# A change to a kernel

A Trainium2 kernel in raw Bass. Each change is traced through the code before it is run; then its result is given, and at the end why.

## The inputs

The reference program's inputs, by name, type and shape:

~~~text
L0_attn_x: float32 [8, 512, 128]
L0_attn_w_qkv: float32 [128, 384]
L0_attn_w_out: float32 [128, 128]
L0_ffn_router_w: float32 [7, 128]
L0_ffn_w_gate: float32 [7, 128, 512]
L0_ffn_w_up: float32 [7, 128, 512]
L0_ffn_w_down: float32 [7, 512, 128]
L0_ffn_sw_gate: float32 [1, 128, 512]
L0_ffn_sw_up: float32 [1, 128, 512]
L0_ffn_sw_down: float32 [1, 512, 128]
L1_attn_W_qkv: float32 [384, 128]
L1_attn_W_out: float32 [128, 128]
L1_ffn_gate_W: float32 [128, 8]
L1_ffn_gate_b: float32 [8]
L1_ffn_W1: float32 [8, 128, 256]
L1_ffn_b1: float32 [8, 256]
L1_ffn_W2: float32 [8, 256, 128]
L1_ffn_b2: float32 [8, 128]
L1_ffn_ln_gamma: float32 [128]
L1_ffn_ln_beta: float32 [128]
~~~

## The kernel

This version passes the check below. Parts that the changes do not touch are left out, as marked.

~~~python
import struct
from contextlib import ExitStack
import concourse.bass as bass
from concourse import mybir
F32 = mybir.dt.float32
BF16 = mybir.dt.bfloat16
U32 = mybir.dt.uint32
I32 = mybir.dt.int32
ALU = mybir.AluOpType
ACT = mybir.ActivationFunctionType
AX = mybir.AxisListType
P = 128
D = 128
S = 512
B = 8
# ... lines 16 to 19 left out
NG = H // HG
# ... lines 21 to 138 left out
def attention(nc, X, const, w, scratch, causal, due=None, gate=None, routed=None):
    L = "c" if causal else "w"
# ... lines 141 to 143 left out
    R = 2 if causal else NT + 1
# ... lines 145 to 147 left out
    LATE = (0, 3) if causal else (2, 2, 2, 0)
# ... lines 149 to 152 left out
    NE = 2 * HG if causal else 10
    VC = 0 if causal else KC
    with nc.cleanup_on_exit(), ExitStack() as ctx:
        def sb(name, shape, dt=F32):
            return ctx.enter_context(nc.sbuf_tensor(L + name, shape, dt))
        def sem(name):
            return nc.alloc_semaphore(name=L + name)
        QS = sb("qs", [P, H, S], BF16)
        KS = sb("ks", [P, H, S], BF16)
        E = routed.E if causal else sb("e", [P, NE, 2 * S])
# ... lines 163 to 178 left out
        if not causal:
            M = sb("m", [P, 2, HG, NT, NT * DIL])
            MD = sb("md", [P, HG, NT, NT * DIL])
        NM = sb("nm", [P, 2, SHIFTS * HG, NT]) if causal else sb("nm", [P, SHIFTS * HG, NT])
# ... lines 183 to 196 left out
        BOTH = sb("both", [P, 2, S])
        ON = BOTH[:, 0, :].rearrange("p (t d) -> p t d", t=NT)
        OT = BOTH[:, 1, :]
        NONES = 2 * NG if causal else 1
        ST = ctx.enter_context(nc.psum_tensor(L + "st", [P, 2, 2 * S], F32))
        SM = ctx.enter_context(nc.psum_tensor(L + "sm", [P, 2, S], F32))
        OA = ctx.enter_context(nc.psum_tensor(L + "oa", [P, S], F32))
        MI = ctx.enter_context(nc.psum_tensor(L + "mi", [P, S], F32))
# ... lines 205 to 214 left out
        s_xt = sem("xt")
# ... lines 216 to 226 left out
        s_st = sem("st")
# ... lines 228 to 246 left out
        if causal:
            WG, WU, WD, XB, WS, YS, SOURCE, s_in = (routed.WG, routed.WU, routed.WD, routed.XB, routed.WS, routed.YS, routed.SOURCE,
# ... lines 249 to 251 left out
            UP = ST[:, :, :].rearrange("p i (w f) -> p i w f", w=2)
            TX, Y = OA[:, 0:P], MI[:, 0:D]
            s_out = [sem(f"out{q}") for q in range(RING0)]
            s_tx, s_rx, s_up, s_sg, s_h, s_y, s_ys = (sem(n) for n in ("stx", "srx", "sup", "ssg", "sh", "sy", "sys"))
            s_wg, s_wu = sem("swg"), sem("swu")
            def word(eng, at):
                return eng.value_load(routed.TAB[0:1, at:at + 1], min_val=0, max_val=(1 << 18) - 1)
            def expert(word, place):
                return (word >> (EBITS * (place + 2))) & (TOP - 1)
# ... lines 261 to 266 left out
        if gate:
# ... lines 268 to 275 left out
            s_gw = sem("gw")
# ... lines 277 to 296 left out
            marks = {}
# ... lines 298 to 305 left out
        def loaded(b):
            return 16 * (2 * SPLIT * (b + 1) + (0 if causal else b))
# ... lines 308 to 408 left out
        SEQ = {"block", "pow", "cast", "ones", "marks", "fill", "results", "early", "norm_stats", "norm_rows", "xT", "proj", "rot", "join", "part1", "left1", "part2", "left2",
# ... lines 410 to 451 left out
        def walk(eng, handlers):
            turn = -1
            for e in order:
                turn += e[0] in BANK
                if e[0] == "ready" and eng is nc.tensor:
# ... lines 457 to 461 left out
                    eng.wait_ge(s_ones, NONES)
# ... lines 463 to 465 left out
                if e[0] in BANK and eng is nc.tensor and turn and not own:
                    eng.wait_ge(*emptied(turn - 1))
                of = (e[1],) if e[0] in SEQ else (e[1], e[1] % NG, e[1] // NG)
# ... lines 469 to 481 left out
        def _(dve):
            def norm_stats(b, turn):
                if not due and b == 0:
                    dve.wait_ge(s_x, 16)
                if not due and b == 1:
                    dve.wait_ge(const["late"], 16 * LATER)
# ... lines 488 to 497 left out
            def norm_rows(b, turn):
# ... lines 499 to 502 left out
                if b:
                    dve.wait_ge(s_xt, b)
# ... lines 505 to 537 left out
            def smax(n, g, b, turn, j):
                hs, t = j // NT, j % NT
                dve.wait_ge(s_sm, SMU * n + j + 1)
                if causal:
# ... lines 542 to 545 left out
                    dve.tensor_reduce(NM[:, n % 2, first:first + heads, t], got, AX.X, ALU.max).then_inc(s_mx, 1)
# ... lines 547 to 552 left out
            def maxima(n, g, b, turn):
# ... lines 554 to 558 left out
                flat = M[:, n % 2, :, :, :].rearrange("p h t k -> p (h t) k")
# ... lines 560 to 566 left out
                dve.tensor_reduce(NM[:, NT * HG:(NT + 1) * HG, :], own, AX.X, ALU.max, negate=True).then_inc(s_mp, 1)
# ... lines 568 to 633 left out
            def routed_block(i, turn):
                if i + 1 < BLOCKS0:
# ... lines 636 to 639 left out
                    if j > 1:
                        dve.wait_ge(s_up, j - 1)
                    dve.tensor_copy(WS[:, j % 2, 1, :], WU[:, bass.ds(e * F0, F0)]).then_inc(s_wu, 1)
                if 0 <= i < BLOCKS0:
                    dve.wait_ge(s_sg, i + 1)
                    dve.tensor_tensor(SG[:, i % 2, :], SG[:, i % 2, :], UP[:, i % 2, 1, :], ALU.mult).then_inc(s_h, 1)
                if i > 0:
                    j = i - 1
                    dve.wait_ge(s_y, j + 1)
# ... lines 649 to 740 left out
        def _(pe):
# ... lines 742 to 760 left out
            def proj(b, turn, side):
                if not due and b == 0 and side == 0:
                    pe.wait_ge(s_w, 32)
                pe.wait_ge(s_xt, b + 1)
# ... lines 765 to 768 left out
            def rot(b, turn, side):
                pe.wait_ge(s_xt, b + 1)
# ... lines 771 to 773 left out
            def turn_rows(i):
# ... lines 775 to 777 left out
                pe.transpose(TX, XB[:, i % QUEUE0, 0:D], const["ident"]).then_inc(s_tx, 1)
            loaded_words = {}
            def routed_block(i, turn):
# ... lines 781 to 784 left out
                if 0 <= i < BLOCKS0:
                    pe.wait_ge(s_rx, i + 1)
                    if i > 1:
                        pe.wait_ge(s_h, i - 1)
# ... lines 789 to 793 left out
                    m.then_inc(s_up, 1)
                if i > 0:
                    j = i - 1
                    e = expert(loaded_words["now"], i % UN - 1)
                    pe.wait_ge(s_h, j + 1)
# ... lines 799 to 803 left out
                    m.then_inc(s_y, 1)
            def values(b, turn, which):
                pe.wait_ge(s_xt, b + 1)
# ... lines 807 to 813 left out
            def smax(n, g, b, turn, j):
                if j == 0:
                    pe.wait_ge(s_rd[g], loaded(b))
# ... lines 817 to 941 left out
            def g_count(q, turn):
                pe.wait_ge(s_r, marks["chosen", q])
# ... lines 944 to 948 left out
        def _(act):
# ... lines 950 to 953 left out
            def norm_rows(b, turn):
                if causal and b >= 2:
                    act.wait_ge(s_shift, b - 1)
                    act.wait_ge(s_xt, b)
# ... lines 958 to 985 left out
            def routed_block(i, turn):
                if i + 1 < BLOCKS0:
# ... lines 988 to 991 left out
                    if j > 1:
                        act.wait_ge(s_up, j - 1)
                    act.copy(WS[:, j % 2, 0, :], WG[:, bass.ds(e * F0, F0)]).then_inc(s_wg, 1)
                    act.wait_ge(s_tx, j + 1)
                    act.copy(RX[:, j % 2, :], TX).then_inc(s_rx, 1)
                if 0 <= i < BLOCKS0:
                    act.wait_ge(s_up, i + 1)
                    if i > 1:
                        act.wait_ge(s_y, i - 1)
                    act.activation(SG[:, i % 2, :], UP[:, i % 2, 0, :], ACT.Silu).then_inc(s_sg, 1)
# ... lines 1002 to 1047 left out
            def g_rows(b, turn):
                act.wait_ge(s_gsh, b + 1)
                room(act, b)
                for t in range(NT):
                    m = act.activation(ROWS[:, b % RING1 * NT + t, 0:D], X[:, b * NT + t, :], ACT.Identity,
                                       bias=gsh[:, b % 2, t:t + 1], scale=grs[:, b % 2, t:t + 1])
                m.then_inc(s_grow, 1)
                act.activation(ROWS[:, rows_of(b), IN_TOKEN].bitcast(U32), const["steps"][:, b * NT:(b + 1) * NT], ACT.Identity,
                               bias=const["row"]).then_inc(s_gtok, 1)
# ... lines 1057 to 1059 left out
            def g_soft(q, turn, part):
                if part == 0:
                    T = NT * (GROUPS[q][1] - GROUPS[q][0])
                    act.wait_ge(s_r, marks["less", q])
                    act.activation(route.V[:, 0:T, :], route.V[:, 0:T, :], ACT.Exp).then_inc(s_gex, 1)
            def finish(b, turn):
                act.wait_ge(s_r, marks["padded"])
                for e in range(1, NE1, 2):
                    at = act.value_load(route.PAD[0:1, 0, e:e + 1], min_val=0, max_val=TOP * CAP - P)
                    act.dma_start(gate.rounds[0][bass.ds(at, P)], gate.ZE[:, 0:IN_ROW]).then_inc(s_pad, 16)
            def g_put(q, turn):
                act.wait_ge(s_r, marks["chosen", q])
# ... lines 1072 to 1079 left out
        def _(pool):
# ... lines 1081 to 1118 left out
            def maxima(n, g, b, turn):
# ... lines 1120 to 1129 left out
                blocks = NM[:, 0:NT * HG, :].rearrange("p (w h) t -> p w (h t)", w=NT)
# ... lines 1131 to 1133 left out
                pool.tensor_tensor(LW[:, :, :], DIF[:, g, :].rearrange("p (a k) -> p a k", a=1).broadcast_to(wide),
                                   const["own"].rearrange("p (w a) -> p w a", a=1).broadcast_to(wide), ALU.mult).then_inc(s_mw, 1)
# ... lines 1136 to 1149 left out
            def fill(b, turn):
# ... lines 1151 to 1155 left out
                for val, c in layouts:
                    pool.memset(val[:, :, :, c + DH:c + OC], float(KINDS)).then_inc(s_init, 1)
            def ones(b, turn, which, g=0):
                if causal:
                    stack, value = (KS, MINUS_ONES) if which else (QS, 0.0)
                    words = stack[:, g * HG:(g + 1) * HG, :].rearrange("p h s -> p (h s)").bitcast(F32)
                    pool.memset(words, value).then_inc(s_ones, 1)
# ... lines 1163 to 1208 left out
            def loads(part, turn):
                if part == 0:
# ... lines 1211 to 1215 left out
                    pool.memset(gate.B2[:, :, :], 0.0).then_inc(s_gb2, 1)
# ... lines 1217 to 1232 left out
            def g_put(q, turn):
                pool.wait_ge(s_r, marks["placed", q])
# ... lines 1235 to 1251 left out
        def _(sp):
# ... lines 1253 to 1255 left out
            def parts_out(b, turn, side):
                if b:
                    sp.wait_ge(s_pt[side], NPT * (b + 1))
                if side == 0 and b >= 2:
                    for g in range(NG):
                        sp.wait_ge(s_rd[g], loaded(b - 2))
# ... lines 1262 to 1287 left out
            def routed_block(i, turn):
                if i > 0:
                    j = i - 1
                    sp.wait_ge(s_ys, j + 1)
                    sp.dma_start(routed.results[j * P:(j + 1) * P], YS[:, j % RING0, :]).then_inc(s_out[j % RING0], 16)
            def ones(b, turn, which, g=0):
# ... lines 1294 to 1297 left out
                ones_ = const["ones_b"][0:SPLIT, :].rearrange("p (a k) -> p a k", a=1).broadcast_to([SPLIT, H * S // P, P])
# ... lines 1299 to 1302 left out
                    sp.wait_ge(s_st, U * (n - NG + 1))
                sp.dma_start(QS[MR0:MR1, g * HG:(g + 1) * HG, :], MR[:, :]).then_inc(s_ml, 16)
                if not causal:
                    sp.dma_start(QS[DR0:DR0 + SPLIT, g * HG:(g + 1) * HG, :], MR[NT * SPLIT * HG:MROWS, :]).then_inc(s_ml, 16)
            def loads(part, turn):
                if part == 0:
                    sp.dma_start(gate.GW[:, :], gate.gate_w).then_inc(s_gload, 16)
# ... lines 1310 to 1317 stand in the diff
                    sp.wait_ge(s_gz, 3)
                    sp.dma_start(gate.rounds[0][SPARE * P:(SPARE + 1) * P], gate.ZE[:, 0:IN_ROW]).then_inc(s_gw, 16)
                    sp.dma_start(gate.rounds[1][SPARE * P:(SPARE + 1) * P], gate.ZE[:, :]).then_inc(s_gw, 16)
                if part == 2:
                    for side in range(2):
                        sp.wait_ge(s_pt[side], NPT * B)
                    sp.dma_start(gate.W2[:, :, :, :], gate.w2.rearrange("e (c h) d -> h e c d", h=P)).then_inc(s_gw, 16)
            def finish(b, turn):
                sp.wait_ge(s_r, marks["padded"])
                for e in range(0, NE1, 2):
                    at = sp.value_load(route.PAD[0:1, 0, e:e + 1], min_val=0, max_val=TOP * CAP - P)
                    sp.dma_start(gate.rounds[0][bass.ds(at, P)], gate.ZE[:, 0:IN_ROW]).then_inc(s_pad, 16)
                sp.wait_ge(s_gw, 16 * 7)
                for i in range(RING1):
                    sp.wait_ge(s_sc[i], 16 * NT * len(range(i, B, RING1)))
                sp.wait_ge(s_pad, 16 * NE1)
            walk(sp, dict(block=routed_block, parts_out=parts_out, ones=ones, stacks=stacks, rows=rows, loads=loads, finish=finish))
def constants():
# ... lines 1336 to 1340 left out
    marks = np.zeros((P, NT), np.float32)
    for i in range(SPLIT):
        marks[MR0 + i:MR0 + NT * SPLIT:SPLIT] = np.eye(NT)
    parts = {
# ... lines 1345 to 1350 left out
        "marks": marks,
# ... lines 1352 to 1361 left out
        "powers": np.tile(8.0 ** np.arange(6, dtype=np.float32), (P, 1)),
# ... lines 1363 to 1366 left out
    at, n = {}, 0
    for name, a in parts.items():
        at[name] = (n, n + a.shape[1])
        n += a.shape[1]
    return np.concatenate([a.astype(np.float32) for a in parts.values()], axis=1), at
def setup(nc, ctx, c_dram, at, x_dram, X, w0qkv, w0out, w1qkv, w1out, w1rot, s_late):
    def sb(name, shape, dt=F32):
        return ctx.enter_context(nc.sbuf_tensor(name, shape, dt))
    const = {}
    C = sb("const", [P, c_dram.shape[1]])
# ... lines 1377 to 1380 left out
    W1 = sb("w1t", [P, 3 * D])
# ... lines 1382 to 1388 left out
    def others(sp):
# ... lines 1390 to 1393 left out
        sp.dma_start(W1[:, :], w1qkv).then_inc(s_late, 16)
# ... lines 1395 to 1403 left out
    return const, {"qkv": W0, "out": WO0}, {"qkv": W1[:, :], "rot": WR1[:, :], "out": WO1[:, :]}
# ... lines 1405 to 1407 left out
NX0 = NE0 + 1
HB0 = F0 // P
NE1 = 8
F1 = 256
HB1 = F1 // P
ROUNDS = 2
BOOST = 0.5
TOP = 8
# ... lines 1416 to 1422 left out
BLOCKS1 = 40
USED1 = 39
LATER = 11
SOON1 = 4
# ... lines 1427 to 1429 left out
ROWS_PLAN = (("g_norm", 10), ("g_shift", 12), ("g_rows", 13), ("g_turn", 14), ("g_logits", 15), ("g_beta", 19))
PAIR_PLAN = ((("g_soft", 21, 0), ("g_soft", 22, 1), ("g_soft", 24, 2), ("g_soft", 27, 3), ("g_soft", 28, 4), ("g_soft", 30, 5), ("g_count", 33), ("g_place", 34), ("g_put", 37)), (39, 43, 47, 48, 48, 50, 53, 55))
SINGLE_PLAN = ((("g_soft", 20, 0), ("g_soft", 21, 1), ("g_soft", 22, 2), ("g_soft", 23, 3), ("g_soft", 25, 4), ("g_soft", 25, 5), ("g_count", 27), ("g_place", 26), ("g_put", 28)), (29, 30, 31, 31))
LOADS_PLAN = (36, 68, 228)
OUT_W = D
OUT_ROW = D + 1
# ... lines 1436 to 1441 stand in the diff
Z0 = IN_ROW
MID_ROW = Z0 + D
TT = B * NT
CAP = B * S + P
UN = 4
EBITS = 3
RBITS = 9
SPARE = TOP * CAP // P
ROWS1 = P << RBITS
NOWHERE = 1 << 17
class Steps:
    def __init__(self, eng, sem):
        self.eng, self.sem, self.n = eng, sem, 0
    def wait(self):
        if self.n:
            self.eng.wait_ge(self.sem, self.n)
# ... lines 1458 to 1464 left out
def across(x, shape):
    return x.rearrange("p (a e) -> p a e", a=1).broadcast_to(shape)
class Routing:
    def __init__(self, nc, ctx, name, const, experts, together, blocks, tiles):
        def sb(n, shape, dt=F32):
            return ctx.enter_context(nc.sbuf_tensor(name + n, shape, dt))
        self.const, self.E, self.together, self.N, self.T = const, experts, together, blocks, tiles
        self.sets = 1 if together else 2
        self.V = sb("V", [P, tiles, TOP])
        self.EQ = sb("EQ", [P, tiles, TOP])
        self.BEST = sb("BEST", [P, 2, tiles])
        self.LOW = sb("LOW", [P, tiles])
        self.HOT = sb("HOT", [P, 2, tiles, TOP])
        self.HB = sb("HB", [P, self.sets, tiles, TOP], BF16)
        self.AT = sb("AT", [P, tiles, TOP])
        self.DEST = sb("DEST", [P, 2, tiles])
        self.IDX = sb("IDX", [P, 2, tiles], U32)
        self.PAD = sb("PAD", [P, self.sets, TOP], U32)
        self.CNT = sb("CNT", [P, TOP])
        self.GT = sb("GT", [P, TOP, TT])
        self.NB = sb("NB", [P, TOP])
        self.SQ = sb("SQ", [P, TOP, TOP])
        self.END = sb("END", [P, TOP])
        self.BEG = sb("BEG", [P, TOP])
        self.K = sb("K", [P, TOP])
# ... lines 1490 to 1501 stand in the diff
        for j in range(2):
            best = self.BEST[:, j, lo:hi]
            st(dve.tensor_reduce, best, V, AX.X, ALU.max)
            st(dve.tensor_tensor, EQ, V, best.rearrange("p (t a) -> p t a", a=1).broadcast_to(wide), ALU.is_equal)
            st(dve.tensor_tensor, EQ, EQ, across(self.const["column_less"], wide), ALU.mult)
            st(dve.tensor_reduce, LOW, EQ, AX.X, ALU.min)
            n = st(dve.tensor_tensor, HOT[:, j], EQ, LOW.rearrange("p (t a) -> p t a", a=1).broadcast_to(wide),
# ... lines 1509 to 1513 left out
        if self.together:
            yield st(dve.tensor_tensor, self.HB[:, 0, lo:hi, :], HOT[:, 0], HOT[:, 1], ALU.add)
        else:
            yield st(dve.tensor_copy, self.HB[:, :, lo:hi, :], HOT)
    def count(self, pe, PO, sem, lo, hi):
        for i in range(self.sets):
            T = PO.shape[2] - 1
            pe.matmul(PO[:, i, lo:hi, :], self.const["before_b"], self.HB[:, i, lo:hi, :], start=(lo == 0 and i == 0),
                      stop=False, skip_group_check=True)
            for t in range(lo, hi):
                m = pe.matmul(PO[:, i, t + 1:T + 1, :], self.const["ones_b"],
                              self.HB[:, i, t:t + 1, :].broadcast_to([P, T - t, TOP]), start=False,
                              stop=(t == T - 1), skip_group_check=True)
        m.then_inc(sem, 1)
    def place(self, st, dve, PO, lo, hi, bases):
        wide = [P, hi - lo, TOP]
        AT, EQ = self.AT[:, lo:hi, :], self.EQ[:, lo:hi, :]
        for j in range(2):
            if j < self.sets:
                st(dve.tensor_tensor, AT, PO[:, j, lo:hi, :], across(bases[j], wide), ALU.add)
            st(dve.tensor_tensor, EQ, AT, self.HOT[:, j, lo:hi, :], ALU.mult)
            st(dve.tensor_reduce, self.DEST[:, j, lo:hi], EQ, AX.X, ALU.add)
        return st(dve.tensor_copy, self.IDX[:, :, lo:hi], self.DEST[:, :, lo:hi])
    def table(self, st, dve, i, total):
        E, N, const = self.E, self.N, self.const
        st(dve.tensor_copy, self.CNT[:, :], total)
        st(dve.tensor_tensor, self.GT[:, :, :], self.CNT[:, :].rearrange("p (e a) -> p e a", a=1).broadcast_to(
            [P, TOP, TT]), across(const["steps"], [P, TOP, TT]), ALU.is_gt)
        st(dve.tensor_reduce, self.NB[:, :], self.GT[:, :, :], AX.X, ALU.add)
        st(dve.tensor_tensor, self.SQ[:, :, :], across(self.NB[:, :], [P, TOP, TOP]),
           const["upto"].rearrange("p (a e) -> p a e", a=TOP), ALU.mult)
        st(dve.tensor_reduce, self.END[:, :], self.SQ[:, :, :], AX.X, ALU.add)
        st(dve.tensor_tensor, self.BEG[:, :], self.END[:, :], self.NB[:, :], ALU.subtract)
        yield
        st(dve.tensor_tensor, self.K[:, :], const["base_block"], self.BEG[:, :], ALU.subtract)
        shape = [P, N, E]
        block = const["block"][:, 0:N].rearrange("p (j a) -> p j a", a=1).broadcast_to(shape)
        GE, ON, RJ = (x[:, :, 0:E] for x in (self.GE, self.ON, self.RJ))
        st(dve.tensor_tensor, GE, block, across(self.END[:, 0:E], shape), ALU.is_ge)
        yield
        st(dve.tensor_tensor, ON, block, across(self.BEG[:, 0:E], shape), ALU.is_ge)
        st(dve.tensor_tensor, ON, ON, GE, ALU.subtract)
        yield
# ... lines 1557 to 1576 stand in the diff
        def sb(name, shape, dt=F32):
# ... lines 1578 to 1590 stand in the diff
        self.YS = const["w0"][:, :].rearrange("p (q d) -> p q d", d=D)
        self.s_in = [nc.alloc_semaphore(name=f"ain{q}") for q in range(QUEUE0)]
def route_and_share(nc, X, const, routed, SLOT, rows_dram, router, gate, up, down, sgate, sup, sdown):
    WG = routed.WG.rearrange("p (e f) -> p e f", e=NX0)
    WU = routed.WU.rearrange("p (e f) -> p e f", e=NX0)
    WD = routed.WD.rearrange("p (e c d) -> p e c d", e=NX0, c=HB0)
    SOURCE, XB, s_in = routed.SOURCE, routed.XB, routed.s_in
    with nc.cleanup_on_exit(), ExitStack() as ctx:
        def sb(name, shape, dt=F32):
            return ctx.enter_context(nc.sbuf_tensor("a" + name, shape, dt))
        def sem(name):
            return nc.alloc_semaphore(name="a" + name)
        def ps(name, shape):
            return ctx.enter_context(nc.psum_tensor("a" + name, shape, F32))
        route = Routing(nc, ctx, "a", const, NE0, True, BLOCKS0, TT)
        RT = sb("rt", [P, NE0])
        ROWS = sb("rows", [P, 2, TT, OUT_ROW])
        XT = sb("xT", [P, B * S])
# ... lines 1609 to 1611 left out
        WHICH = sb("which", [P, 2, TT], U32)
# ... lines 1613 to 1618 left out
        HB = sb("hb", [P, RING, BLOCKS0])
# ... lines 1620 to 1624 left out
        HT = sb("ht", [P, 3, S])
        G = ps("g", [P, 2, S])
        U = ps("u", [P, 2, S])
        Y = ps("y", [P, NT * D])
        TP = ps("tp", [P, S])
        RB = ps("rb", [P, S])
        INV = RB[:, TT * TOP:TT * TOP + BLOCKS0]
        RB = RB[:, 0:TT * TOP].rearrange("p (t e) -> p t e", e=TOP)
# ... lines 1633 to 1646 left out
        s_xt = sem("xt")
# ... lines 1648 to 1651 left out
        s_words = sem("words")
# ... lines 1653 to 1658 left out
        s_h = sem("h")
        s_y = sem("y")
        s_c = sem("c")
        K, SH = HB0, NE0
        TH = TT // 2
        marks = {}
# ... lines 1665 to 1744 left out
        def _(dve):
# ... lines 1746 to 1784 left out
            def ranks():
                both = [P, 2 * TT, TOP]
                def flat(x):
                    return x[:, :, :].rearrange("p j t -> p (j t)")
# ... lines 1789 to 1804 left out
            def slots():
                both = [P, 2 * TT, TOP]
# ... lines 1807 to 1812 left out
            def owners():
                shape = [P, BLOCKS0, TOP]
# ... lines 1815 to 1826 left out
            def words():
                W = BLOCKS0 // UN + 1
                st(dve.memset, route.EJ[:, :], 0.0)
                st.wait()
                dve.wait_ge(s_words, 1)
                st(dve.tensor_copy, route.EJ[:, 2:2 + BLOCKS0], WORDS)
                st(dve.tensor_tensor, route.WE[:, :, :], bass.AP(route.EJ, 0, [[BLOCKS0 + 2 * UN, P], [UN, W], [1, UN + 2]]),
                   const["powers"].rearrange("p (a d) -> p a d", a=1).broadcast_to([P, W, UN + 2]), ALU.mult)
                st(dve.tensor_reduce, route.WF[:, 0:W], route.WE[:, :, :], AX.X, ALU.add)
                st(dve.tensor_copy, routed.TAB[:, :], route.WF[:, 0:W])
# ... lines 1837 to 1843 left out
            def hidden(n):
                dve.wait_ge(s_sg, n + 1)
                if n > 2:
                    dve.wait_ge(s_y, n - 2)
                dve.tensor_tensor(HT[:, n % 3, :], SG[:, n % 2, :], U[:, n % 2, :], ALU.mult).then_inc(s_h, 1)
            def add(b):
                now = X[:, b * NT:(b + 1) * NT, :].rearrange("p t d -> p (t d)")
                dve.wait_ge(s_y, K * (b + 1))
                dve.wait_ge(s_xn, b + 1)
                dve.tensor_tensor(now, now, Y[:, :], ALU.add).then_inc(s_c, 1)
# ... lines 1854 to 1859 left out
        def _(sp):
            sp.dma_start(WG[:, SH, :], sgate[0]).then_inc(s_shared[0], 16)
            sp.dma_start(RT[:, :], router).then_inc(s_rw, 16)
            sp.dma_start(WU[:, SH, :], sup[0]).then_inc(s_shared[1], 16)
            sp.dma_start(WD[:, SH, :, :], sdown[0].rearrange("(c h) d -> h c d", h=P)).then_inc(s_shared[2], 16)
            for dst, routed in ((WG, gate), (WU, up)):
                sp.dma_start(dst[:, 0:NE0, :], routed.rearrange("e d h -> d e h")).then_inc(s_w, 16)
            for e in range(NE0):
                sp.dma_start(WD[:, e, :, :], down[e].rearrange("(c h) d -> h c d", h=P)).then_inc(s_w, 16)
            def place(h):
                sp.wait_ge(s_xn, (h + 1) * B // 2)
                sp.wait_ge(s_r, marks["weighed", h])
# ... lines 1872 to 1879 left out
        def _(pe):
            for _ in range(WARM0):
                pe.matmul(G[:, 0, :], const["ident"], const["cos"], start=True, stop=True)
            def turn(b):
                pe.wait_ge(s_xt0, b + 1)
                if b:
                    pe.wait_ge(s_xt, b)
# ... lines 1887 to 1889 left out
            def logits(b):
                if b == 0:
                    pe.wait_ge(s_rw, 16)
                else:
                    pe.wait_ge(s_r, marks["taken", b - 1])
                pe.wait_ge(s_xt, b + 1)
# ... lines 1896 to 1899 left out
            def count(h):
                pe.wait_ge(s_r, marks["chosen", h])
                route.count(pe, PO, s_po, h * TH, (h + 1) * TH)
            def gate_(n):
                b, k = divmod(n, K)
                if k == 0:
                    pe.wait_ge(s_xt, b + 1)
                if n > 1:
                    pe.wait_ge(s_h, n - 1)
# ... lines 1909 to 1914 left out
            def down_(n):
                b, k = divmod(n, K)
                pe.wait_ge(s_h, n + 1)
# ... lines 1918 to 1924 left out
                m.then_inc(s_y, 1)
# ... lines 1926 to 1931 left out
            def owners():
                pe.wait_ge(s_r, marks["owners"])
# ... lines 1934 to 1937 left out
        def _(act):
            def rows(b, j):
                act.wait_ge(s_sh, b + 1)
                for t in range(NT):
                    m = act.activation(ROWS[:, j, b * NT + t, 0:D], X[:, b * NT + t, :], ACT.Identity,
                                       bias=shift[:, b, t:t + 1], scale=rstd[:, b, t:t + 1])
                m.then_inc((s_xt0, s_xn)[j], 1)
            def turn(b):
                act.wait_ge(s_tp, b + 1)
                act.copy(XT[:, b * S:(b + 1) * S], TP[:, :]).then_inc(s_xt, 1)
            def weights_(h):
                w = W12[:, 1, half(h)]
                act.wait_ge(s_r, marks["apart", h])
                act.activation(w, w, ACT.Tanh, scale=0.5).then_inc(s_e, 1)
            def gate_(n):
                act.wait_ge(s_gu, n + 1)
                if n > 1:
                    act.wait_ge(s_h, n - 1)
# ... lines 1956 to 1960 left out
        def _(pool):
# ... lines 1962 to 1967 left out
            def invert(i):
                if i == 0:
                    pool.wait_ge(s_r, marks["slots"])
# ... lines 1971 to 1979 left out
            for q in range(FIRST0):
                pool.indirect_dma_start(XB[:, q, :], None, rows_dram,
                                        bass.IndirectOffsetOnAxis(ap=SOURCE[:, q:q + 1], axis=0)).then_inc(s_in[q], 16)
class Gate:
    def __init__(self, nc, ctx, const, routed, rounds, gate_w, gate_b, w1, b1, w2, b2, gamma, beta):
        def sb(name, shape, dt=F32):
            return ctx.enter_context(nc.sbuf_tensor("b" + name, shape, dt))
# ... lines 1987 to 1996 stand in the diff
        self.GB = sb("gb", [P, NE1])
        self.ROWS = routed.ROWS[:, :].rearrange("p (t n) -> p t n", n=IN_ROW)
        self.ZE = sb("ze", [P, MID_ROW])
        self.BASE = sb("base", [P, 2, 2, TOP])
        self.COUNT = sb("count", [P, 2, TOP])
        self.AT = sb("at", [P, 2, 2 * NT, TOP])
# ... lines 2003 to 2040 stand in the diff
            return ctx.enter_context(nc.sbuf_tensor("b" + name, shape, dt))
        def sem(name):
# ... lines 2043 to 2050 stand in the diff
        rstd = sb("rstd", [P, K])
        eps = sb("eps", [P, 1])
        root = sb("root", [P, 1])
        UP = ps("up", [P, 2, HB, S])
        TX = ps("tx", [P, 2, S])
        Y = ps("y", [P, 2, S])
        s_bo, s_pad, s_tab = sem("sbo"), sem("spad"), sem("stab")
        s_bn, s_mv, s_sd, s_rs, s_u, s_o, s_eps, s_root = (
# ... lines 2059 to 2093 stand in the diff
                        q = j % Q
                        x = R[:, q, 0:D]
                        y = Y[:, j % 2, 0:D]
                        dve.wait_ge(p.s_y, j + 1)
                        dve.scalar_tensor_tensor(z0(q), y, R[:, q, IN_W0:IN_W0 + 1], x, ALU.mult, ALU.add
                                                 ).then_inc(p.s_z, 1)
                        dve.scalar_tensor_tensor(x, y, BOOST, x, ALU.mult, ALU.add).then_inc(s_bo, 1)
                marks["table"] = st.n
            def second(p):
                for i in range(1, N + 2):
                    if i - 1 < N:
                        j = i - 1
                        q = j % Q
                        dve.wait_ge(p.s_y, j + 1)
                        dve.scalar_tensor_tensor(z0(q), Y[:, j % 2, 0:D], R[:, q, IN_W1:IN_W1 + 1], z0(q), ALU.mult,
                                                 ALU.add).then_inc(p.s_z, 1)
                    if i > 1:
                        j = i - 2
                        dve.wait_ge(s_mv, j + 1)
                        dve.scalar_tensor_tensor(z0(j % Q), z0(j % Q), mv[:, j % K, 0:1], GA[:, :], ALU.subtract,
                                                 ALU.mult).then_inc(s_u, 1)
                    if i - 1 < N:
                        j = i - 1
                        dve.wait_ge(p.s_z, j + 1)
                        dve.bn_stats(stats[:, j % 4, :], z0(j % Q)).then_inc(s_bn, 1)
                    if i > 1:
                        j = i - 2
                        dve.wait_ge(s_sd, j + 1)
                        dve.reciprocal(rstd[:, j % K:j % K + 1], std[:, j % K:j % K + 1]).then_inc(s_rs, 1)
                    if i - 1 < N:
                        j = i - 1
                        dve.wait_ge(s_bn, j + 1)
                        dve.bn_aggr(mv[:, j % K, :], stats[:, j % 4, :]).then_inc(s_mv, 1)
# ... lines 2127 to 2133 stand in the diff
            dve.memset(eps[:, :], EPS).then_inc(s_eps, 1)
            first(both[0])
            second(both[1])
        @block.sync
        def _(sp):
# ... lines 2139 to 2155 stand in the diff
                        sp.dma_start(rows[1][bass.ds(at, P)], gate.ZE[:, :]).then_inc(s_pad, 16)
            for p in both:
                loads(p)
            for q in range(Q):
                sp.wait_ge(both[1].s_out[q], 16 * len(range(q, N, Q)))
        @block.tensor
        def _(pe):
# ... lines 2163 to 2195 stand in the diff
                products(p)
# ... lines 2197 to 2228 stand in the diff
                middle(p)
        @block.gpsimd
        def _(pool):
            for p in both:
                to = IN_TOKEN if p.r else IN_NEXT
                for i in range(N):
                    q = i % Q
# ... lines 2236 to 2242 stand in the diff
                                            bounds_check=B * S - 1 if p.r else ROWS1 - 1, oob_is_err=False
                                            ).then_inc(p.s_out[q], 16)
def build(nc, c, x, w0qkv, w0out, router, gate, up, down, sgate, sup, sdown, w1qkv, w1out, gate_w, gate_b, w1, b1, w2, b2,
          gamma, beta, w1rot, out):
    at = constants()[1]
    with ExitStack() as ctx:
        X = ctx.enter_context(nc.sbuf_tensor("X", [P, B * NT, D], F32))
        s_late = nc.alloc_semaphore(name="late")
        const, attn0, attn1 = setup(nc, ctx, c, at, x, X, w0qkv, w0out, w1qkv, w1out, w1rot, s_late)
        parts = nc.dram_tensor("qk_parts", [2, 2, COPIES[1] * DH, H, S], BF16).ap()
        attention(nc, X, const, attn0, parts, False)
        rows = nc.dram_tensor("rows_0", [2 * B * S, OUT_ROW], F32).ap()
        results = nc.dram_tensor("results_0", [BLOCKS0 * P, D], F32).ap()
        slots = ctx.enter_context(nc.sbuf_tensor("slots", [P, 2, TT], U32))
        rounds = [nc.dram_tensor(f"rows_{i + 1}", [ROWS1, n], F32).ap() for i, n in enumerate((IN_ROW, MID_ROW))]
        routed = Routed(nc, ctx, const, rows, results)
        route_and_share(nc, X, const, routed, slots, rows, router, gate, up, down, sgate, sup, sdown)
        second = Gate(nc, ctx, const, routed, rounds, gate_w, gate_b, w1, b1, w2, b2, gamma, beta)
        attention(nc, X, const, attn1, parts, True, (slots, results), second, routed)
# ... lines 2262 to 2266 left out
def kernel(**inputs):
# ... lines 2268 to 2279 left out
    arrays["L1_ffn_b1"] = np.ascontiguousarray(arrays["L1_ffn_b1"].reshape(NE1 * HB1, P).T)
    args = [nc.dram_tensor(name, a.shape, mybir.dt.from_np(a.dtype), kind="ExternalInput").ap()
# ... lines 2282 to 2286 left out
~~~

## The check

Each version is built for the chip and then run in the instruction-level simulator with its race detector on. The run must end, and the outputs must be finite and agree with the reference within bounds. A version can fail by a data race, a semaphore race, a deadlock, NaN or inf, wrong values, a read of memory that it has not written, or a refusal by the build. The simulator fills memory that was never written with NaN and refuses most reads of bytes that still belong to an earlier tile.

## Change 1, to the kernel above

~~~diff
--- before.py
+++ after.py
@@ -1310,8 +1310,8 @@
                     sp.dma_start(gate.GB[:, :], gate.gate_b.partition_broadcast(P)).then_inc(s_gload, 16)
                     sp.dma_start(gate.BE[:, :], gate.beta.partition_broadcast(P)).then_inc(s_gbeta, 16)
                 if part == 1:
-                    sp.dma_start(gate.W1[:, :, :], gate.w1.rearrange("e d h -> d e h")).then_inc(s_gw, 16)
-                    sp.dma_start(gate.B1[:, :, :], gate.b1.rearrange("h (e c) -> h e c", c=HB1)).then_inc(s_gw, 16)
+                    sp.dma_start(gate.W1[:, :, 0:F1], gate.w1.rearrange("e d h -> d e h")).then_inc(s_gw, 16)
+                    sp.dma_start(gate.W1[:, :, F1:FW], gate.b1.rearrange("h (e c) -> h e c", c=HB1)).then_inc(s_gw, 16)
                     sp.wait_ge(s_gb2, 1)
                     sp.dma_start(gate.B2[0:1, :, :], gate.b2.rearrange("(a e) d -> a e d", a=1)).then_inc(s_gw, 16)
                     sp.dma_start(gate.GA[:, :], gate.gamma.partition_broadcast(P)).then_inc(s_gw, 16)
@@ -1436,6 +1436,8 @@
 RING = 8
 FARBITS = 13
 FAR = 1 << FARBITS
+FW = F1 + HB1
+LOADED = 8
 IN_XB = D
 IN_TOKEN, IN_W0, IN_W1, IN_NEXT = range(2 * D, 2 * D + 4)
 IN_ROW = 2 * D + 4
@@ -1490,12 +1492,15 @@
         self.GE = sb("GE", [P, blocks, TOP])
         self.ON = sb("ON", [P, blocks, TOP])
         self.RJ = sb("RJ", [P, blocks, TOP])
-        self.EJ = sb("EJ", [P, blocks + 2 * UN])
-        self.RB = sb("RB", [P, blocks])
-        words = blocks // UN + 1
-        self.WE = sb("WE", [P, words, UN + 2])
-        self.WF = sb("WF", [P, words + blocks // 2])
-        self.TAB = sb("TAB", [P, self.sets, words + blocks // 2], I32)
+        if together:
+            self.EJ = sb("EJ", [P, blocks + 2 * UN])
+            self.RB = sb("RB", [P, blocks])
+            words = blocks // UN + 1
+            self.WE = sb("WE", [P, words, UN + 2])
+            self.WF = sb("WF", [P, words])
+        else:
+            self.ER = sb("ER", [P, 2, blocks])
+            self.TAB = sb("TAB", [P, 2, 2, blocks], I32)
     def choose(self, st, dve, lo, hi):
         wide = [P, hi - lo, TOP]
         V, EQ, LOW, HOT = self.V[:, lo:hi, :], self.EQ[:, lo:hi, :], self.LOW[:, lo:hi], self.HOT[:, :, lo:hi, :]
@@ -1557,20 +1562,13 @@
         st(dve.tensor_tensor, RJ, block, across(self.K[:, 0:E], shape), ALU.add)
         st(dve.tensor_tensor, RJ, RJ, ON, ALU.mult)
         yield
-        st(dve.memset, self.EJ[:, :], 0.0)
-        st(dve.tensor_reduce, self.EJ[:, 2:2 + N], GE, AX.X, ALU.add)
-        st(dve.tensor_scalar, self.EJ[:, :], self.EJ[:, :], float(TOP - 1), None, ALU.min)
-        st(dve.tensor_reduce, self.RB[:, :], RJ, AX.X, ALU.add)
-        st(dve.scalar_tensor_tensor, self.RB[:, :], GE[:, :, E - 1], float(SPARE), self.RB[:, :], ALU.mult, ALU.add)
+        EJ, RB = self.ER[:, 0, :], self.ER[:, 1, :]
+        st(dve.tensor_reduce, EJ, GE, AX.X, ALU.add)
+        st(dve.tensor_scalar, EJ, EJ, float(TOP - 1), None, ALU.min)
         yield
-        W = N // UN + 1
-        st(dve.tensor_tensor, self.WE[:, :, :], bass.AP(self.EJ, 0, [[N + 2 * UN, P], [UN, W], [1, UN + 2]]),
-           const["powers"].rearrange("p (a d) -> p a d", a=1).broadcast_to([P, W, UN + 2]), ALU.mult)
-        st(dve.tensor_reduce, self.WF[:, 0:W], self.WE[:, :, :], AX.X, ALU.add)
-        pairs = self.RB[:, :].rearrange("p (j two) -> p j two", two=2)
-        st(dve.scalar_tensor_tensor, self.WF[:, W:], pairs[:, :, 1], float(1 << RBITS), pairs[:, :, 0], ALU.mult,
-           ALU.add)
-        n = st(dve.tensor_copy, self.TAB[:, i, :], self.WF[:, :])
+        st(dve.tensor_reduce, RB, RJ, AX.X, ALU.add)
+        st(dve.scalar_tensor_tensor, RB, GE[:, :, E - 1], float(SPARE), RB, ALU.mult, ALU.add)
+        n = st(dve.tensor_copy, self.TAB[:, i, :, :], self.ER[:, :, :])
         yield n
 class Routed:
     def __init__(self, nc, ctx, const, rows, results):
@@ -1578,13 +1576,13 @@
             return ctx.enter_context(nc.sbuf_tensor("a" + name, shape, dt))
         self.rows, self.results = rows, results
         self.E = sb("e", [P, 2 * HG, 2 * S])
-        self.LATE = sb("late", [P, NX0 * HB0 * D])
+        self.LATE = sb("late", [P, NX0 * HB0 * D + NE1 * HB1])
         self.ROWS = sb("ring", [P, RING1 * NT * IN_ROW])
         self.SOURCE = sb("source", [P, BLOCKS0], U32)
         self.TAB = sb("tab", [P, BLOCKS0 // UN + 1], I32)
         flat = self.E[:, :, :].rearrange("p e n -> p (e n)")
         self.WG, self.WU = flat[:, 0:NX0 * F0], flat[:, NX0 * F0:2 * NX0 * F0]
-        self.WD = self.LATE[:, :]
+        self.WD = self.LATE[:, 0:NX0 * HB0 * D]
         at = QUEUE0 * OUT_ROW
         self.XB = self.ROWS[:, 0:at].rearrange("p (q n) -> p q n", n=OUT_ROW)
         self.WS = self.ROWS[:, at:at + 4 * F0].rearrange("p (i w f) -> p i w f", i=2, w=2)
@@ -1987,10 +1985,9 @@
         self.rounds, self.gate_w, self.gate_b, self.w1, self.b1, self.w2, self.b2, self.gamma, self.beta = (
             rounds, gate_w, gate_b, w1, b1, w2, b2, gamma, beta)
         self.LATE = routed.LATE
-        self.W1 = routed.LATE[:, 0:NE1 * F1].rearrange("p (e f) -> p e f", e=NE1)
+        self.W1 = routed.LATE[:, 0:NE1 * FW].rearrange("p (e f) -> p e f", e=NE1)
         self.W2 = sb("w2", [P, NE1, HB1, D])
-        self.B1 = sb("b1", [P, NE1, HB1])
-        self.B2 = routed.LATE[:, NE1 * F1:NE1 * (F1 + D)].rearrange("p (e d) -> p e d", e=NE1)
+        self.B2 = routed.LATE[:, NE1 * FW:NE1 * (FW + D)].rearrange("p (e d) -> p e d", e=NE1)
         self.GA = sb("ga", [P, D])
         self.BE = sb("be", [P, D])
         self.GW = sb("gw", [P, NE1])
@@ -2003,38 +2000,31 @@
         self.EQ = sb("eq", [P, 2, 2 * NT, TOP])
         self.route = Routing(nc, ctx, "b", const, NE1, False, BLOCKS1, 2 * NT)
     def sums(self):
-        return self.LATE[:, NE1 * (F1 + D):NE1 * (F1 + 2 * D)].rearrange("p (i s) -> p i s", i=2)
+        return self.LATE[:, NE1 * (FW + D):NE1 * (FW + 2 * D)].rearrange("p (i s) -> p i s", i=2)
     def early(self):
         both = self.W2[:, :, :, :].rearrange("p e c d -> p (e c d)").rearrange("p (k s n) -> p k s n", k=2, s=2)
         return both[:, 0], both[:, 1]
     def flat(self):
         return (self.W1[:, :, :].rearrange("p e f -> p (e f)"), self.W2[:, :, :, :].rearrange("p e c d -> p (e c d)"),
-                self.B1[:, :, :].rearrange("p e c -> p (e c)"), self.B2[:, :, :].rearrange("p e d -> p (e d)"))
+                self.B2[:, :, :].rearrange("p e d -> p (e d)"))
 class Pass:
-    def __init__(self, nc, ctx, r):
+    def __init__(self, nc, r):
         name = f"b{r}"
         Q = QUEUE1
-        def sb(n, shape):
-            return ctx.enter_context(nc.sbuf_tensor(name + n, shape, F32))
         def sem(n):
             return nc.alloc_semaphore(name=name + n)
         self.r = r
         self.width = MID_ROW if r else IN_ROW
-        self.XT = sb("xt", [P, 2, P])
-        self.WS = sb("ws", [P, 2, F1])
-        self.HT = sb("ht", [P, 2, HB1, P])
         self.s_in = [sem(f"in{q}") for q in range(Q)]
         self.s_out = [sem(f"ot{q}") for q in range(Q)]
-        self.s_tx, self.s_xt, self.s_ws, self.s_up, self.s_y, self.s_z = (
-            sem(n) for n in ("stx", "sxt", "sws", "sup", "sy", "sz"))
+        self.s_tx, self.s_xt, self.s_up, self.s_y, self.s_z = (sem(n) for n in ("stx", "sxt", "sup", "sy", "sz"))
         self.s_h = [sem(f"sh{c}") for c in range(HB1)]
 def expert_passes(nc, const, gate, goals):
     N = USED1
     Q = QUEUE1
     K = 8
-    F = F1
     HB = HB1
-    W1, W2, B1, B2 = gate.flat()
+    W1, W2, B2 = gate.flat()
     GA, rows = gate.GA, gate.rounds
     with nc.cleanup_on_exit(), ExitStack() as ctx:
         def sb(name, shape, dt=F32):
@@ -2043,8 +2033,11 @@
             return nc.alloc_semaphore(name="b" + name)
         def ps(name, shape):
             return ctx.enter_context(nc.psum_tensor("b" + name, shape, F32))
-        both = [Pass(nc, ctx, r) for r in range(ROUNDS)]
+        both = [Pass(nc, r) for r in range(ROUNDS)]
         R = sb("r", [P, Q, MID_ROW])
+        XT = sb("xt", [P, 2, P])
+        WS = sb("ws", [P, 3, FW])
+        HT = sb("ht", [P, 2, HB1, P])
         stats = sb("stats", [P, 4, 6])
         mv = sb("mv", [P, K, 2])
         std = sb("std", [P, K])
@@ -2059,35 +2052,27 @@
             sem(n) for n in ("sbn", "smv", "ssd", "srs", "su", "so", "seps", "sroot"))
         marks = {}
         block = ctx.enter_context(nc.Block())
-        def word(eng, r, at):
-            return eng.value_load(gate.route.TAB[0:1, r, at:at + 1], min_val=0, max_val=(1 << 18) - 1)
-        def words(eng, r):
-            if r:
-                eng.wait_ge(s_tab, marks["table"])
-            return [word(eng, r, at) for at in range(SOON1)]
-        def more(eng, r, known):
-            if len(known) * UN < N:
-                known.append(word(eng, r, len(known)))
-        def expert(known, i):
-            return (known[i // UN] >> (EBITS * (i % UN + 2))) & (TOP - 1)
+        def loaded(engine, r, k, i, below):
+            return nc.values_load_multi_w_load_instructions(
+                gate.route.TAB[0:1, r, k, i:min(i + LOADED, N)], engines=[engine], min_val=0, max_val=below - 1,
+                skip_runtime_bounds_check_because="the table is a sum of one-hot terms over experts and regions, clamped"
+            )[1]
+        def experts(engine, r, i):
+            return loaded(engine, r, 0, i, NE1)
         def z0(q):
             return R[:, q, Z0:Z0 + D]
-        def bias(known, i, c):
-            return B1[:, bass.ds(expert(known, i) * HB + c, 1)]
+        def bias(i, c):
+            return WS[:, i % 3, F1 + c:F1 + c + 1]
         @block.vector
         def _(dve):
             def first(p):
-                known = words(dve, 0)
                 st = Steps(dve, s_tab)
                 later = gate.route.table(st, dve, 1, gate.COUNT[:, 1, :])
                 for i in range(N + 1):
-                    more(dve, 0, known)
                     next(later, None)
                     if i < N:
                         dve.wait_ge(p.s_up, i + 1)
-                        if i > 1:
-                            dve.wait_ge(p.s_y, i - 1)
-                        dve.tensor_scalar(p.HT[:, i % 2, 0, :], UP[:, i % 2, 0, 0:P], bias(known, i, 0), 0.0, ALU.add,
+                        dve.tensor_scalar(HT[:, i % 2, 0, :], UP[:, i % 2, 0, 0:P], bias(i, 0), 0.0, ALU.add,
                                           ALU.max).then_inc(p.s_h[0], 1)
                     if i > 0:
                         j = i - 1
@@ -2127,7 +2112,6 @@
                     if i > 1:
                         j = i - 2
                         q = j % Q
-                        dve.wait_ge(s_u, j + 1)
                         dve.wait_ge(s_rs, j + 1)
                         dve.scalar_tensor_tensor(z0(q), z0(q), rstd[:, j % K:j % K + 1], R[:, q, IN_XB:IN_XB + D],
                                                  ALU.mult, ALU.add).then_inc(s_o, 1)
@@ -2139,17 +2123,17 @@
             def loads(p):
                 for i in range(N):
                     q = i % Q
-                    if i % 2 == 0:
+                    if i % LOADED == 0:
                         if i == 0 and p.r:
                             sp.wait_ge(s_tab, marks["table"])
-                        pair = word(sp, p.r, BLOCKS1 // UN + 1 + i // 2)
+                        regions = loaded(mybir.EngineType.SP, p.r, 1, i, 1 << RBITS)
                     if i == 0 and p.r:
                         sp.wait_ge(s_pad, 16 * NE1)
                         for k in range(Q):
                             sp.wait_ge(both[0].s_out[k], 16 * len(range(k, N, Q)))
                     if i >= Q:
                         sp.wait_ge(p.s_out[q], 16 * (i // Q))
-                    at = ((pair >> (RBITS * (i % 2))) & ((1 << RBITS) - 1)) * P
+                    at = regions[i % LOADED] * P
                     sp.dma_start(R[:, q, 0:p.width], rows[p.r][bass.ds(at, P)]).then_inc(p.s_in[q], 16)
                     if p.r == 0 and i % 4 == 3 and i // 4 < NE1:
                         at = sp.value_load(gate.route.PAD[0:1, 1, i // 4:i // 4 + 1], min_val=0, max_val=TOP * CAP - P)
@@ -2163,33 +2147,30 @@
             def products(p):
                 def turn_rows(i):
                     pe.wait_ge(p.s_in[i % Q], 16 * (i // Q) + 16)
-                    if i > 1:
-                        pe.wait_ge(p.s_xt, i - 1)
                     pe.transpose(TX[:, i % 2, 0:P], R[:, i % Q, 0:D], const["ident"]).then_inc(p.s_tx, 1)
-                known = words(pe, p.r)
+                if p.r:
+                    pe.wait_ge(s_tab, marks["table"])
                 turn_rows(0)
                 for i in range(N + 1):
-                    more(pe, p.r, known)
                     if i + 1 < N:
                         turn_rows(i + 1)
                     if i < N:
-                        pe.wait_ge(p.s_ws, i + 1)
                         pe.wait_ge(p.s_xt, i + 1)
                         for c in range(HB):
-                            if i > 1:
-                                pe.wait_ge(p.s_h[c], i - 1)
-                            m = pe.matmul(UP[:, i % 2, c, 0:P], p.WS[:, i % 2, c * P:(c + 1) * P], p.XT[:, i % 2, :],
+                            m = pe.matmul(UP[:, i % 2, c, 0:P], WS[:, i % 3, c * P:(c + 1) * P], XT[:, i % 2, :],
                                           start=True, stop=True)
                         m.then_inc(p.s_up, 1)
                     if i > 0:
                         j = i - 1
-                        e = expert(known, j)
+                        if j % LOADED == 0:
+                            known = experts(mybir.EngineType.PE, p.r, j)
+                        e = known[j % LOADED]
                         if j > 1:
                             pe.wait_ge(p.s_z if p.r else s_bo, j - 1)
                         pe.matmul(Y[:, j % 2, 0:D], const["ones"], B2[:, bass.ds(e * D, D)], start=True, stop=False)
                         for c in range(HB):
                             pe.wait_ge(p.s_h[c], j + 1)
-                            m = pe.matmul(Y[:, j % 2, 0:D], p.HT[:, j % 2, c, :], W2[:, bass.ds(e * HB * D + c * D, D)],
+                            m = pe.matmul(Y[:, j % 2, 0:D], HT[:, j % 2, c, :], W2[:, bass.ds(e * HB * D + c * D, D)],
                                           start=False, stop=(c == HB - 1))
                         m.then_inc(p.s_y, 1)
             for p in both:
@@ -2197,32 +2178,30 @@
         @block.scalar
         def _(act):
             def middle(p):
-                known = words(act, p.r)
+                if p.r:
+                    act.wait_ge(s_tab, marks["table"])
+                    act.wait_ge(both[0].s_y, N)
                 for i in range(-1, N + 2):
-                    more(act, p.r, known)
                     if i + 1 < N:
                         j = i + 1
-                        e = expert(known, j)
-                        if j > 1:
-                            act.wait_ge(p.s_up, j - 1)
-                        act.copy(p.WS[:, j % 2, :], W1[:, bass.ds(e * F, F)]).then_inc(p.s_ws, 1)
+                        if j % LOADED == 0:
+                            known = experts(mybir.EngineType.Activation, p.r, j)
+                        if j > 2:
+                            act.wait_ge(p.s_y, j - 2)
+                        act.copy(WS[:, j % 3, :], W1[:, bass.ds(known[j % LOADED] * FW, FW)])
                         if j == 0 and p.r:
                             act.wait_ge(s_eps, 1)
                             act.activation(root[:, :], eps[:, :], ACT.Sqrt, bias=eps[:, :]).then_inc(s_root, 1)
                         act.wait_ge(p.s_tx, j + 1)
-                        act.copy(p.XT[:, j % 2, :], TX[:, j % 2, 0:P]).then_inc(p.s_xt, 1)
+                        act.copy(XT[:, j % 2, :], TX[:, j % 2, 0:P]).then_inc(p.s_xt, 1)
                     if 0 <= i < N:
                         act.wait_ge(p.s_up, i + 1)
-                        if i > 1:
-                            act.wait_ge(p.s_y, i - 1)
                         for c in range(0 if p.r else 1, HB):
-                            act.activation(p.HT[:, i % 2, c, :], UP[:, i % 2, c, 0:P], ACT.Relu, bias=bias(known, i, c)
+                            act.activation(HT[:, i % 2, c, :], UP[:, i % 2, c, 0:P], ACT.Relu, bias=bias(i, c)
                                            ).then_inc(p.s_h[c], 1)
                     if p.r and 0 <= i - 2 < N:
                         j = i - 2
                         act.wait_ge(s_mv, j + 1)
-                        if j >= K:
-                            act.wait_ge(s_o, j - K + 1)
                         act.activation(std[:, j % K:j % K + 1], mv[:, j % K, 1:2], ACT.Sqrt, bias=eps[:, :]
                                        ).then_inc(s_sd, 1)
             for p in both:
@@ -2236,7 +2215,6 @@
                     if p.r:
                         pool.wait_ge(s_o, i + 1)
                     else:
-                        pool.wait_ge(p.s_z, i + 1)
                         pool.wait_ge(s_bo, i + 1)
                     at = bass.IndirectOffsetOnAxis(ap=R[:, q, to:to + 1].bitcast(U32), axis=0)
                     pool.indirect_dma_start(goals[p.r], at, z0(q) if p.r else R[:, q, :], None,
~~~

### Trace

1. Hunks in order.
 - `loads` part 1: b1 now goes to `gate.W1[:, :, F1:FW]` and w1 to `0:F1`.
 - Constants: `FW` = 258 and `LOADED` = 8 are added.
 - `Routing`: EJ/RB/WE/WF exist only when `together`. Otherwise there are `ER` [P,2,40] and `TAB` [P,2,2,40].
 - `table`: packing is removed.
 - `Routed`: LATE grows by 16 floats, and WD keeps its old length.
 - `Gate`: W1 stride becomes 258, B1 is gone, B2 and `sums` shift by 16.
 - `Pass`: XT/WS/HT become shared and `s_ws` is gone.
 - `expert_passes`: register loads come in eights. WS has 3 slots. Removed waits are s_y before HT, s_u, s_xt in `turn_rows`, s_ws, s_h before UP, s_up before WS, s_o before std, and s_z on pool. Waits on s_y before WS and at the start of pass 1 are added.

2. LATE layout. W1 ends at 8*258 = 2064, B2 at 2064+1024 = 3088, `sums` at 4112. The former end was 8*(256+256) = 4096, which fitted in NX0*HB0*D, so the new size is at least 4096+16 = 4112. It fits. W1, B2 and `sums` stay disjoint.
 Columns 2048:2064 pass from B2 (pool memset) to W1 (SP DMA). SP issues the W1 and b1 DMAs of part 1 with no printed wait in front of them. Its order after the WD reads comes from earlier SP waits such as `sp.wait_ge(s_ys, j + 1)`, and the plan lines are left out. The 16 columns have the same WD readers as 0:2048, so no new dependence shows.

3. The b1 DMA has destination [128,8,2] and source "h e c", also [128,8,2]. The w1 DMA has [128,8,256] on both sides, and their bytes are disjoint. The s_gw total is W1, b1, B2, GA, two spare rows and W2, which is 7, matching `16 * 7`. Both land before the first `act.copy` from W1 in the later block.

4. Table. `EJ, RB = self.ER[:, 0, :], self.ER[:, 1, :]` are each [P,40], and the reduces give [P,40]. EJ is clamped to 7. RB in spare blocks is 264, below 512. The copy is [P,2,40] to [P,2,40], fp32 to int32, exact. Both halves of ER are written before the copy. The number of yields is unchanged. The `together` routing still uses EJ, WE and WF with W = blocks//UN+1 columns, which is WF's new width. It writes `routed.TAB`, not its own TAB.

5. Register loads. `i:min(i + LOADED, N)` gives 0:8 up to 32:39, so the last group has seven values and `known[38 % 8]` = index 6 exists. Maximum offsets: W1 is 7*258+258 = 2064, B2 is 896+128 = 1024, and rows are 511*128+128 = 65536 = ROWS1. Pass 1 loads come after `wait_ge(s_tab, marks["table"])` on SP, PE and ACT. During pass 0 DVE writes TAB[:,1] while the others load TAB[0:1,0], which are different bytes. The register helper's internals are not printed. At most eight words are held per group, against up to ten before.

6. Is WS complete when PE reads it? ACT issues the WS copy with no increment, then the XT copy with s_xt. PE waits `s_xt, i + 1`. The Trainium skill's GPSIMD and PSUM pages do not settle this for ACT, but its "PSUM — Partial Sum Buffer" page calls the ScalarE queue strict FIFO, and an increment on an engine instruction fires on its completion. The XT copy also waits on s_tx and sits behind the WS copy, so its completion follows that of WS. ACT's own bias read comes after `wait_ge(p.s_up, i + 1)`, which follows PE's matmul and s_xt. DVE's bias read follows the same s_up.

7. WS slot reuse. Trip j=3 writes slot 0 after s_y >= 1, so Y(0) is complete. Y(0) followed s_h[0] and s_h[1] >= 1, so the DVE and ACT bias reads are over, and UP(0) preceded it on PE. j=20 waits for 18, so Y(17) is done; slot 2 was last used by 17. j=38 waits for 36, covering 35. In pass 1, j=0,1,2 have no wait of their own, but `act.wait_ge(both[0].s_y, N)` at 39 retires all of pass 0. WS is closed.

8. XT[j%2] was read by UP(j-2). ACT waits s_tx >= j+1. `turn_rows(j)` is issued in PE trip j-1, after UP(j-2) of trip j-2, and the skill's TensorE page says matmuls complete in program order. For j=2, s_tx 3 follows UP(0). For j=38, s_tx 39 follows UP(36).

9. TX[i%2] without the s_xt wait: `turn_rows(i+1)` in trip i needs the copy of i-1 done. Trip i-1 waited s_xt >= i before UP(i-1). For trip 1, writing TX[0], trip 0 waited s_xt >= 1. At pass 1 start every s_xt of pass 0 had been waited on.

10. UP[i%2,c] without s_h: the readers of UP(i-2) increment s_h to i-1. Trip i-1's Y(i-2) waits `s_h[c], j + 1` = i-1 for both c. So DVE and ACT have left those banks before UP(i). UP takes four banks, TX two, Y two; DVE and ACT read different c in pass 0.

11. HT[i%2] was read by Y(i-2), issued in PE trip i-1 before UP(i). Both writers wait s_up >= i+1, which implies Y(i-2) is complete. Pass 1 trip 0 writes HT[0] after pass 1's UP(0), behind all PE work of pass 0.

12. Does Y[0] in pass 1 overtake pass 0's last reader? PE `turn_rows(0)` needs s_in of pass 1. SP issues that load after all of `both[0].s_out`, and pool issued those after s_bo 39. It is ordered.

13. DVE removals. Before the final z0 operation, s_rs >= j+1 comes from a reciprocal issued behind the s_u operation, and the skill gives DVE strict FIFO order, with an explicit wait and intervening work between producer and consumer. For std[j%8], ACT waits s_mv >= j+1; bn_aggr(j) is issued long after reciprocal(j-8), its last reader. mv slots remain ordered by DVE's wait on s_sd.

14. Pool: s_bo(i+1) is incremented by the DVE operation right behind the s_z one. Its completion covers the write of z0 that the DMA sends out, by the same queue order.

15. Deadlock check. ACT trip i waits s_y >= i-1, then s_tx i+2, then s_up i+1. Y(i-2) needs s_h from ACT trip i-2 (and DVE in pass 0), plus s_bo or s_z >= i-3. In pass 1 DVE at i waits s_sd >= i-1, from ACT trip i, while PE needs only z from DVE trip i-3. The old code already waited s_y >= i-1 in this trip. At the pass boundary Y(38) needs only work of pass 0, so the new wait at 39 is met. No cycle appears.

16. Weighing. Every removed wait has a standing transitive chain, and the layout arithmetic agrees exactly. The riskiest new access is the shared three-slot WS, written without its own semaphore. It is closed by `act.wait_ge(p.s_y, j - 2)`, `act.wait_ge(both[0].s_y, N)` and the s_xt increment behind it. Residual risk lies in the unseen register helper and left-out users of LATE. The forecast is a pass.

Verdict before the run: it passes the check (chance of passing: 86 in 100).

### Result

The version passed the check. It also gave the right result on a Trainium2 chip.

## Why change 1 passed

A near version failed with a data race:

~~~text
RaceCondition: Single-core race (core 0)
WRITE(b0ws) without proper synchronization with prior op READ(b0ws) which is DVE instruction #2328, but this WRITE is only synchronized with DVE instructions through #2320.
Prior Instruction I-26998 : DVE TensorScalarPtr wait:S[b0sup]>=1 out=[dt.float32@b0ht_set:[[512, 128], [1, 128]]] in=[dt.float32@bup_set:[[2048, 128], [1, 128]], dt.float32@b0ws_set+256:[[516, 128], [1, 1]], 0] op0=AluOpType.add reverse0=False op1=AluOpType.max reverse1=False apply_transpose=False is_tensor_scalar_addr=False is_scalar_tensor_tensor=False is_tensor_tensor_scan=False negate_second_output=False  update:S[b0sh0]++1
[cut]
~~~

From that version to this one:

~~~diff
--- before.py
+++ after.py
@@ -2009,20 +2009,14 @@
                 self.B2[:, :, :].rearrange("p e d -> p (e d)"))
 class Pass:
-    def __init__(self, nc, ctx, r):
+    def __init__(self, nc, r):
         name = f"b{r}"
         Q = QUEUE1
-        def sb(n, shape):
-            return ctx.enter_context(nc.sbuf_tensor(name + n, shape, F32))
         def sem(n):
             return nc.alloc_semaphore(name=name + n)
         self.r = r
         self.width = MID_ROW if r else IN_ROW
-        self.XT = sb("xt", [P, 2, P])
-        self.WS = sb("ws", [P, 2, FW])
-        self.HT = sb("ht", [P, 2, HB1, P])
         self.s_in = [sem(f"in{q}") for q in range(Q)]
         self.s_out = [sem(f"ot{q}") for q in range(Q)]
-        self.s_tx, self.s_xt, self.s_ws, self.s_up, self.s_y, self.s_z = (
-            sem(n) for n in ("stx", "sxt", "sws", "sup", "sy", "sz"))
+        self.s_tx, self.s_xt, self.s_up, self.s_y, self.s_z = (sem(n) for n in ("stx", "sxt", "sup", "sy", "sz"))
         self.s_h = [sem(f"sh{c}") for c in range(HB1)]
 def expert_passes(nc, const, gate, goals):
@@ -2040,6 +2034,9 @@
         def ps(name, shape):
             return ctx.enter_context(nc.psum_tensor("b" + name, shape, F32))
-        both = [Pass(nc, ctx, r) for r in range(ROUNDS)]
+        both = [Pass(nc, r) for r in range(ROUNDS)]
         R = sb("r", [P, Q, MID_ROW])
+        XT = sb("xt", [P, 2, P])
+        WS = sb("ws", [P, 3, FW])
+        HT = sb("ht", [P, 2, HB1, P])
         stats = sb("stats", [P, 4, 6])
         mv = sb("mv", [P, K, 2])
@@ -2065,6 +2062,6 @@
         def z0(q):
             return R[:, q, Z0:Z0 + D]
-        def bias(p, i, c):
-            return p.WS[:, i % 2, F1 + c:F1 + c + 1]
+        def bias(i, c):
+            return WS[:, i % 3, F1 + c:F1 + c + 1]
         @block.vector
         def _(dve):
@@ -2076,5 +2073,5 @@
                     if i < N:
                         dve.wait_ge(p.s_up, i + 1)
-                        dve.tensor_scalar(p.HT[:, i % 2, 0, :], UP[:, i % 2, 0, 0:P], bias(p, i, 0), 0.0, ALU.add,
+                        dve.tensor_scalar(HT[:, i % 2, 0, :], UP[:, i % 2, 0, 0:P], bias(i, 0), 0.0, ALU.add,
                                           ALU.max).then_inc(p.s_h[0], 1)
                     if i > 0:
@@ -2161,5 +2158,5 @@
                         pe.wait_ge(p.s_xt, i + 1)
                         for c in range(HB):
-                            m = pe.matmul(UP[:, i % 2, c, 0:P], p.WS[:, i % 2, c * P:(c + 1) * P], p.XT[:, i % 2, :],
+                            m = pe.matmul(UP[:, i % 2, c, 0:P], WS[:, i % 3, c * P:(c + 1) * P], XT[:, i % 2, :],
                                           start=True, stop=True)
                         m.then_inc(p.s_up, 1)
@@ -2174,5 +2171,5 @@
                         for c in range(HB):
                             pe.wait_ge(p.s_h[c], j + 1)
-                            m = pe.matmul(Y[:, j % 2, 0:D], p.HT[:, j % 2, c, :], W2[:, bass.ds(e * HB * D + c * D, D)],
+                            m = pe.matmul(Y[:, j % 2, 0:D], HT[:, j % 2, c, :], W2[:, bass.ds(e * HB * D + c * D, D)],
                                           start=False, stop=(c == HB - 1))
                         m.then_inc(p.s_y, 1)
@@ -2184,4 +2181,5 @@
                 if p.r:
                     act.wait_ge(s_tab, marks["table"])
+                    act.wait_ge(both[0].s_y, N)
                 for i in range(-1, N + 2):
                     if i + 1 < N:
@@ -2189,14 +2187,16 @@
                         if j % LOADED == 0:
                             known = experts(mybir.EngineType.Activation, p.r, j)
-                        act.copy(p.WS[:, j % 2, :], W1[:, bass.ds(known[j % LOADED] * FW, FW)])
+                        if j > 2:
+                            act.wait_ge(p.s_y, j - 2)
+                        act.copy(WS[:, j % 3, :], W1[:, bass.ds(known[j % LOADED] * FW, FW)])
                         if j == 0 and p.r:
                             act.wait_ge(s_eps, 1)
                             act.activation(root[:, :], eps[:, :], ACT.Sqrt, bias=eps[:, :]).then_inc(s_root, 1)
                         act.wait_ge(p.s_tx, j + 1)
-                        act.copy(p.XT[:, j % 2, :], TX[:, j % 2, 0:P]).then_inc(p.s_xt, 1)
+                        act.copy(XT[:, j % 2, :], TX[:, j % 2, 0:P]).then_inc(p.s_xt, 1)
                     if 0 <= i < N:
                         act.wait_ge(p.s_up, i + 1)
                         for c in range(0 if p.r else 1, HB):
-                            act.activation(p.HT[:, i % 2, c, :], UP[:, i % 2, c, 0:P], ACT.Relu, bias=bias(p, i, c)
+                            act.activation(HT[:, i % 2, c, :], UP[:, i % 2, c, 0:P], ACT.Relu, bias=bias(i, c)
                                            ).then_inc(p.s_h[c], 1)
                     if p.r and 0 <= i - 2 < N:
~~~

The riskiest place is a reused WS slot. ACT overwrites it, PE reads it as weights, and DVE (ACT too) reads its bias columns.

In the near version `p.WS` had two slots and no wait stood before the copy. Through `act.wait_ge(p.s_up, i + 1)` in the trip before, ACT knew that the UP matmul on that slot was done. The DVE `tensor_scalar` waits on the same s_up, so nothing put its bias read before ACT's next write. The message names that read: slot 0 at `b0ws_set+256`, `wait:S[b0sup]>=1`, trip 0. The unnamed write is likely ACT's copy for j = 2.

Here slot j % 3 was last used by j-3, and `act.wait_ge(p.s_y, j - 2)` means Y(j-3) is complete. Y(j-3) came after `pe.wait_ge(p.s_h[c], j + 1)` for both c. So the DVE and ACT bias reads are over, and UP(j-3) is earlier on PE. For j = 3, s_y >= 1 covers trip 0.

WS, XT and HT now serve both passes, and `act.wait_ge(both[0].s_y, N)` covers the change of pass. The deciding rule comes from the message and the code: with no drain or barrier between, an engine's write needs a chain of waits back to every earlier reader on another engine, and s_up reaches only PE's read.

The trace in hindsight. Step 7 decided it: it names PE, DVE and ACT as readers of the slot and recounts correctly (j = 3 waits 1, j = 20 waits 18, j = 38 waits 36). Step 6 says the "PSUM pages do not settle this" and then leans on that page. It and steps 13 and 14 infer completion order from strict FIFO for ACT or DVE; the race detector accepted this, and the separate chip run gave the right result. Step 2 rests on left-out lines for the order of the LATE loads after the WD readers, and step 5 on the unprinted register helper. The pass settles these for the checker only.

To carry over. When a ring buffer's reuse waits are thinned out or its slots renumbered, list every engine that reads the slot, small bias columns included, and follow the remaining wait back to each of those reads. A semaphore that the reader itself waits on does not show that the read is over.
